# A change to a kernel

A Trainium2 kernel in Tile. Each change is traced through the code before it is run; then its result is given, and at the end why.

## The inputs

From the reference program:

~~~python
kernel_name = 'mk_macaron_d2_jaxref_r4_e44e8f'
~~~

The reference program's inputs, by name, type and shape:

~~~text
L0_attn_x: float32 [2, 2048, 256]
L0_attn_Wq: float32 [256, 256]
L0_attn_Wk: float32 [256, 256]
L0_attn_Wv: float32 [256, 256]
L0_attn_Wff: float32 [256, 256]
L0_attn_bff: float32 [256]
L0_ffn_gate_w: float32 [6, 256]
L0_ffn_gate_b: float32 [6]
L0_ffn_ew1: float32 [6, 256, 256]
L0_ffn_ew2: float32 [6, 256, 256]
L0_ffn_ew3: float32 [6, 256, 256]
L0_ffn_fc1: float32 [256, 256]
L0_ffn_fc2: float32 [256, 256]
L0_ffn_fc3: float32 [256, 256]
L1_attn_w_q: float32 [256, 256]
L1_attn_w_k: float32 [256, 256]
L1_attn_w_v: float32 [256, 256]
L1_attn_w_o: float32 [256, 256]
L1_attn_rel_emb: float32 [65, 16]
L1_ffn_wf: float32 [256, 256]
L1_ffn_uf: float32 [256, 256]
L1_ffn_bf: float32 [256]
L1_ffn_wi: float32 [256, 256]
L1_ffn_ui: float32 [256, 256]
L1_ffn_bi: float32 [256]
L1_ffn_wc: float32 [256, 256]
L1_ffn_uc: float32 [256, 256]
L1_ffn_bc: float32 [256]
L1_ffn_wo: float32 [256, 256]
L1_ffn_uo: float32 [256, 256]
L1_ffn_bo: float32 [256]
L1_ffn_in_c: float32 [256]
~~~

## The kernel

This version passes the check below. Parts that the changes do not touch are left out, as marked.

~~~python
from contextlib import ExitStack
import concourse.bass as bass
import concourse.tile as tile
from concourse import mybir
from concourse.bass import ds, ts
from concourse.bass_types import dram_disjoint_views
from concourse.masks import make_identity
from concourse._compat import with_exitstack
F32 = mybir.dt.float32
AF = mybir.ActivationFunctionType
ALU = mybir.AluOpType
AX = mybir.AxisListType
PSUM = bass.MemoryType.PSUM
DRAM = bass.MemoryType.DRAM
P = 128
B = 2
S = 2048
D = 256
H = 16
DH = 16
NT = B * S
NC = NT // P
TB = 512
NTB = NT // TB
CPB = TB // P
SB = S // TB
NKB = S // P
NE = 6
NF = NE + 1
G = 4
J = 4
BAND = 32
BW = P + BAND
UW = 288
MASKED = -1e30
EPS = 1e-5
@with_exitstack
def macaron_kernel(ctx: ExitStack, tc: tile.TileContext, t: dict, out: bass.AP):
    nc = tc.nc
    const = ctx.enter_context(tc.tile_pool(name="const", bufs=1))
    ident = const.tile([P, P], F32, name="ident")
# ... lines 42 to 53 stand in the diff
    def bank():
        return psum.tile([P, TB], F32, name="s")
    def tokens_slot():
        return slots.tile([P, CPB, D], F32, name="b")
    def features_slot():
        return slots.tile([P, 2, TB], F32, name="b")
    def pool(stack, name, bufs=1, side=None):
        return stack.enter_context(
            tc.tile_pool(name=name, bufs=bufs, side=side, reuse_waits="tile")
        )
    class Norm:
        def __init__(self):
            self.mv, self.rstd, self.xn, self.xnT = {}, {}, {}, {}
        def stat(self, b, c):
            if c == 0:
                self.mv[b] = small.tile([P, CPB, 2], F32, name="mv", bufs=NTB)
            st = small.tile([P, nc.vector.BN_STATS_DIM], F32, name="bnst")
            nc.vector.bn_stats(out=st, in_=x[:, b * CPB + c, :])
            nc.vector.bn_aggr(out=self.mv[b][:, c, :], in_=st)
        def root(self, b):
            ve = small.tile([P, CPB], F32, name="ve")
            nc.gpsimd.tensor_scalar_add(ve, self.mv[b][:, :, 1], EPS)
            self.rstd[b] = small.tile([P, CPB], F32, name="rstd", bufs=NTB)
# ... lines 77 to 81 left out
        def normal(self, b, engine, dst=None):
            self.xn[b] = tokens_slot() if dst is None else dst
            mv, rstd = self.mv.pop(b), self.rstd.pop(b)
            for c in range(CPB):
                engine.tensor_scalar(
                    self.xn[b][:, c, :], x[:, b * CPB + c, :], mv[:, c, 0:1],
                    rstd[:, c : c + 1], ALU.subtract, ALU.mult,
                )
        def turn(self, b):
            self.xnT[b] = features_slot()
            for kc in range(2):
                pt = bank()
                for c in range(CPB):
                    nc.tensor.transpose(pt[:, ts(c, P)], self.xn[b][:, c, ts(kc, P)], ident)
                nc.scalar.copy(self.xnT[b][:, kc, :], pt)
    def load(pool, name, src=None):
        src = t[name] if src is None else src
        w = pool.tile(list(src.shape), F32, name=name)
        nc.sync.dma_start(out=w, in_=src)
# ... lines 101 to 115 stand in the diff
                ps, lhsT=w[:, kc, cols], rhs=rhs[:, kc, :],
                start=start and kc == 0, stop=stop and kc == 1,
            )
    E_ = mybir.EngineType
    ENGINES = {E_.PE, E_.Activation, E_.DVE, E_.Pool, E_.SP}
# ... lines 121 to 123 left out
    EW = 3 * D
    dram0 = ctx.enter_context(tc.tile_pool(name="dram0", bufs=1, space=DRAM))
    places = [dram0.tile([NST * P, D], F32, name=f"places{h}") for h in range(2)]
    results = [dram0.tile([NST * P, D], F32, name=f"results{h}") for h in range(2)]
    views = [dram_disjoint_views(p_, 2 * HC) for p_ in places]
    def moe(w, ws, gate_w, gate_b, rev, tri, iota, z, behind, last, gathered):
        with ExitStack() as s:
            keep = pool(s, "moe_keep")
            sm = pool(s, "moe_sm")
            wk = pool(s, "moe_wk", 3)
            ones = keep.tile([P, P], F32, name="ones")
# ... lines 135 to 137 left out
            def norm(b):
                normal(b)
                if b not in xnT:
                    z.turn(b)
# ... lines 142 to 144 left out
            def normal(b):
                if b not in xn:
                    z.normal(b, nc.vector, keep.tile([P, CPB, D], F32, name=f"xn{b}"))
            def some(shape, name, dtype=F32):
                return sm.tile(shape, dtype, name=name)
            def route(h):
# ... lines 151 to 158 left out
                lgT = wk.tile([P, TB], F32, name="lgT", bufs=1)
                nc.scalar.copy(lgT, pg)
# ... lines 161 to 164 left out
                nc.vector.tensor_tensor(
                    prob.rearrange("p (j c) e -> p c j e", j=HB),
                    pl.rearrange("p (c j r) -> p c j r", c=CPB, j=HB)[:, :, :, 0:NE],
                    gate_b.rearrange("p (a o) e -> p a o e", o=1).to_broadcast([P, CPB, HB, NE]),
                    ALU.add,
# ... lines 170 to 178 left out
                for i in range(2):
                    src = prob if i == 0 else rest
# ... lines 181 to 198 left out
            def sort(h):
# ... lines 200 to 217 left out
                tiles = some([P, NE], "tiles")
# ... lines 219 to 229 left out
                row = some([P, 1, NE], "row")
# ... lines 231 to 237 left out
                at = place[h] = small.tile([P, 2 * HC], mybir.dt.int32, name="at", bufs=2)
# ... lines 239 to 288 left out
            def experts(exi, between):
# ... lines 290 to 297 left out
                def tile_in(n):
                    h, i = tiles[n]
                    if i % GROUP == 0:
                        k = min(GROUP, NST - i)
                        _, vs = nc.values_load_multi_w_load_instructions(
# ... lines 303 to 324 left out
                def turn(n):
                    ph = bank()
                    for kc in range(2):
                        nc.tensor.transpose(ph[:, ts(kc, P)], h_[n][:, ts(kc, P)], ident)
                    hT[n] = wk.tile([P, D], F32, name="hT")
                    nc.vector.tensor_copy(hT[n], ph[:, 0:D])
# ... lines 331 to 402 left out
            norm(4)
            norm(5)
# ... lines 405 to 411 left out
            norm(6)
            norm(7)
# ... lines 414 to 428 left out
            def rest(n):
                for _ in range(n):
                    c = next(chunks, None)
                    if c is not None:
# ... lines 433 to 442 left out
            if gathered is None:
# ... lines 444 to 446 left out
    HV = H // 2
    VW = DH + 1
    class Jobs(dict):
        def at(self, step, fn, *args):
            self.setdefault(step, []).append((fn, args))
        def run(self, step):
# ... lines 453 to 459 stand in the diff
            self.due = Jobs()
            self.mnegs = []
            for n in range(2):
# ... lines 463 to 471 stand in the diff
        def begin(self, unit):
            self.unit = unit
            self.due.run(unit)
            self.due.pop(unit, None)
# ... lines 476 to 485 stand in the diff
            if c == CPB - 1:
                self.norm.root(blk)
                self.norm.normal(blk, nc.gpsimd)
                self.add_bias(blk)
        def add_bias(self, blk):
            if self.bias is not None:
                xs = x[:, ts(blk, CPB), :]
                nc.gpsimd.tensor_tensor(xs, xs, self.bias.to_broadcast([P, CPB, D]), ALU.add)
        def ln_transpose(self, b, qc):
            self.norm.turn(b * SB + qc)
            del self.norm.xn[b * SB + qc]
        def xnT(self, b, qc):
            return self.norm.xnT[b * SB + qc]
        def values(self, v, wv, b, qc, half, row):
            w = HV * VW
            dst = v[:, :, 0:w].rearrange("p k (h d) -> p k h d", d=VW)
            pv = bank()
            for c in range(CPB):
                for kc in range(2):
                    nc.tensor.matmul(
                        pv[:, ts(c, P)], lhsT=self.xnT(b, qc)[:, kc, ts(c, P)],
                        rhs=wv[:, kc, ts(half, P)], start=kc == 0, stop=kc == 1,
                    )
            pv = pv.rearrange("p (k h d) -> p k h d", k=CPB, h=HV)
            if row is None:
                nc.scalar.copy(dst[:, :, :, 0:DH], pv)
            else:
                nc.vector.tensor_tensor(
                    dst[:, :, :, 0:DH], pv,
                    row.rearrange("p (o h d) -> p o h d", o=1, h=1)
                    .to_broadcast([P, CPB, HV, DH]), ALU.add,
                )
        def pad_values(self, v):
            w = HV * VW
            nc.scalar.activation(
                v[:, :, w:], ident[:, 0 : CPB * (DH - 1)].rearrange("p (k d) -> p k d", k=CPB),
                AF.Copy, scale=0.0,
            )
            nc.scalar.activation(
                v[:, :, 0:w].rearrange("p k (h d) -> p k h d", d=VW)[:, :, :, DH],
                ident[:, 0 : CPB * HV].rearrange("p (k h) -> p k h", k=CPB),
                AF.Copy, scale=0.0, bias=1.0,
            )
        def subtract(self, t):
# ... lines 530 to 535 left out
            nc.vector.tensor_tensor(self.q[t], self.q[t], pm, ALU.add)
        def gather(self, t, pv, parts, q0=0):
            part = self.wk.tile([P, TB], F32, name="part", bufs=parts + 2)
            nc.scalar.copy(part[:, q0:], pv[:, q0:])
# ... lines 540 to 543 left out
            self.later(1, nc.gpsimd.tensor_tensor, o, o, part[:, q0:], ALU.add)
        def divide(self, t, b, qc, g, own):
            if (b, qc) not in self.cn:
                self.cn[b, qc] = (
                    self.wk.tile([P, CPB, D], F32, name="cn") if own else tokens_slot()
# ... lines 549 to 552 left out
            po = po.rearrange("p (a j r) -> p a j r", a=CPB, j=J)
            r = self.wk.tile([P, CPB, J, 1], F32, name="r")
            nc.vector.reciprocal(r, po[:, :, :, DH : DH + 1])
            nc.vector.tensor_tensor(
                self.cn[b, qc][:, :, ts(g, J * DH)].rearrange("p a (j d) -> p a j d", j=J),
                po[:, :, :, 0:DH], r.to_broadcast([P, CPB, J, DH]), ALU.mult,
            )
        def outputs_T(self, b, qc):
            self.cT[b, qc] = features_slot()
            for kc in range(2):
# ... lines 563 to 567 left out
                nc.scalar.copy(self.cT[b, qc][:, kc, :], pt)
        def outputs(self, b, qc, half):
            po = bank()
            for c in range(2):
                for kc in range(2):
                    nc.tensor.matmul(
                        po[:, ts(c, D)], lhsT=self.cT[b, qc][:, kc, ts(half * 2 + c, P)],
                        rhs=self.wo[:, kc, :], start=kc == 0, stop=kc == 1,
                    )
            c0 = (b * SB + qc) * CPB
            xs = x[:, ds(c0 + half * 2, 2), :].rearrange("p c d -> p (c d)")
            nc.vector.tensor_tensor(xs, po, xs, ALU.add)
    dram1 = ctx.enter_context(tc.tile_pool(name="dram1", bufs=1, space=DRAM))
    dramp = ctx.enter_context(tc.tile_pool(name="dramp", bufs=2, space=DRAM))
    skew = []
    def fill_skew():
        with ExitStack() as s:
            fp = pool(s, "fill")
            fill = fp.tile([P, UW], F32, name="fill")
            nc.gpsimd.memset(fill[:, 0 : P + BAND], 0.0)
            nc.gpsimd.memset(fill[:, P + BAND :], MASKED)
            for n in range(2):
                u = dram1.tile([CPB * J, P * UW], F32, name=f"skew{n}")
                for m in range(CPB * J):
                    nc.sync.dma_start(out=u[m].rearrange("(r w) -> r w", w=UW), in_=fill)
# ... lines 593 to 620 stand in the diff
                    v[b, half] = vs[(2 * b + half) % 3]
                if 2 * b + half < 3:
                    z.pad_values(vs[2 * b + half][:, ts(qc, CPB), :])
# ... lines 624 to 636 stand in the diff
                qb, kc = u // SB, u % SB
                ps = bank()
                nc.tensor.matmul(
                    ps, lhsT=q[t][rows(j), ts(qb, P)], rhs=kT[b, g][rows(j), ts(kc, TB)],
                    start=True, stop=True,
                )
# ... lines 643 to 649 stand in the diff
                nc.tensor.matmul(
                    st, lhsT=kT[b, g][rows(j), ts(kb, P)], rhs=q[t][rows(j), :],
                    start=True, stop=True,
                )
                z.pTs[t, kb, j] = wk.tile([P, TB], F32, name="pT", bufs=8)
                nc.scalar.activation(z.pTs[t, kb, j], st, AF.Exp)
            def weighted(t, kb):
                b, qc, g = groups[t]
                pv = bank()
                for j in range(J):
                    h = (g % 2) * J + j
                    nc.tensor.matmul(
                        pv[rows(j), :], lhsT=v[b, g // 2][:, kb, ds(h * VW, 32)],
                        rhs=z.pTs.pop((t, kb, j)), start=True, stop=True,
                    )
                z.gather(t, pv, 4)
# ... lines 666 to 668 left out
            for t in range(NG):
                at(PER * t + 8, z.subtract, t)
            for b in range(B):
                first = b * SB * G * PER
                for qc in range(SB) if b else ():
                    for c in range(CPB):
                        at(first - 43 + 4 * qc + c, z.ln_stats, b, qc, c)
                    at(first - 37 + 4 * qc, z.ln_transpose, b, qc)
                for qc in range(0 if b else SB):
                    norm.xn.pop(qc)
                    at(-1, z.add_bias, qc)
                for g in range(0, G, 2):
                    for qc in range(SB):
                        at(first - 7 + PER * g + qc if b else -1, keys, b, g, qc)
                for half in range(2):
                    for qc in range(SB):
                        due = first + 1 + 16 * half + qc
                        at(due if b else -1, vals, b, half, qc)
            for t, (b, qc, g) in enumerate(groups):
                if t % 2 == 0:
                    at(PER * t - 2, queries, t)
                at(PER * t + 18, z.divide, t, b, qc, g, True)
                if g == G - 1:
# ... lines 692 to 695 left out
            for step, fn, *args in tail:
                at(PER * NG + step, fn, *args)
            for step in range(min(jobs), max(jobs) + 1):
                todo = jobs.get(step, [])
                for n in range(2):
# ... lines 701 to 703 left out
                    exps = 0 <= te < NG
# ... lines 705 to 716 left out
    def recurrence(w, norm, store, rest, normals, turns):
        with ExitStack() as s:
            keep = pool(s, "rec_keep")
            wk = pool(s, "rec_wk", 2)
# ... lines 721 to 741 left out
            def turn(cb):
                for step in range(2):
                    if step * SB + cb not in norm.xnT:
                        norm.turn(step * SB + cb)
                    norm.xn.pop(step * SB + cb)
            def xnT(cb, step):
                return norm.xnT[step * SB + cb]
            def gate(cb, step, m):
                g = {}
                for n, fn in GATES:
# ... lines 752 to 755 left out
                    bias = bias0[n] if step == 0 else w[f"b{n}"]
# ... lines 757 to 770 left out
            def final(cb):
                cu = wk.tile([P, CPB, D], F32, name="cu")
                for half in range(CPB // 2):
                    po = bank()
                    for c in range(2):
                        for kc in range(2):
                            nc.tensor.matmul(
                                po[:, ts(c, D)], lhsT=c2[cb][:, kc, ts(half * 2 + c, P)],
                                rhs=w["uo"][:, kc, :], start=kc == 0, stop=kc == 1,
                            )
                    nc.vector.tensor_tensor(
                        cu[:, ds(half * 2, 2), :], po.rearrange("p (c d) -> p c d", c=2),
                        w["bo"].to_broadcast([P, 2, D]), ALU.add,
                    )
                return cu
            def output(cb, step, half, cu):
                po = bank()
                for c in range(2):
                    for kc in range(2):
                        nc.tensor.matmul(
                            po[:, ts(c, D)], lhsT=xnT(cb, step)[:, kc, ts(half * 2 + c, P)],
                            rhs=w["wo"][:, kc, :], start=kc == 0, stop=kc == 1,
                        )
                hs = wk.tile([P, TB], F32, name="hs", bufs=3)
                nc.vector.tensor_tensor(
                    hs, po, cu[:, ds(half * 2, 2), :].rearrange("p c d -> p (c d)"), ALU.add
                )
                nc.scalar.activation(hs, hs, AF.Tanh)
                ch = (step * SB + cb) * CPB + half * 2
                xs = x[:, ch : ch + 2, :].rearrange("p c d -> p (c d)")
                nc.vector.scalar_tensor_tensor(xs, hs, 0.5, xs, ALU.mult, ALU.add)
                if store:
                    nc.sync.dma_start(out=x_out[:, ds(ch, 2), :], in_=x[:, ds(ch, 2), :])
# ... lines 804 to 810 left out
            turn(0)
# ... lines 812 to 815 left out
            turn(1)
            for cb in range(SB):
                if cb + 1 < SB:
# ... lines 819 to 821 left out
                if cb + 2 < SB:
# ... lines 823 to 825 left out
                if cb + 2 < SB:
                    turn(cb + 2)
                turns(cb)
                gate(cb, 1, 1)
                if cb:
                    outputs(cb - 1)
            outputs(SB - 1)
# ... lines 833 to 839 stand in the diff
                groups += [(b, 1, g) for g in range(G)]
                for g in range(0, G, 2):
# ... lines 842 to 848 stand in the diff
            for n in range(NBAND):
                a_ = z.keep.tile([P, P - BAND + CPB * J * BW], F32, name=f"band{n}")
                nc.gpsimd.memset(a_[:, 0 : P - BAND], 0.0)
                leads.append(a_)
            def tables(b, qc):
# ... lines 854 to 892 stand in the diff
            def vals(b, qc, half):
                v[b, qc, half] = vs[2 * qc + half]
                if b == 0:
                    z.pad_values(vs[2 * qc + half])
# ... lines 897 to 909 stand in the diff
                for qb in range(CPB):
                    nc.tensor.matmul(
                        pr[:, ts(qb, P)], lhsT=q[t][:, ts(qb, P)], rhs=relk,
                        start=True, stop=True,
                    )
                u = wk.tile([P, CPB * J, BAND], F32, name="s2", bufs=4)
                nc.scalar.copy(u.rearrange("p a d -> p (a d)"), pr)
# ... lines 917 to 920 left out
            def band_load(t):
                flat = skew[t % len(skew)]
                lead[t] = leads[t % NBAND]
                c = band[t] = lead[t][:, P - BAND :].rearrange(
                    "p (a j k) -> p a j k", a=CPB, j=J
                )
                nc.sync.dma_start(
# ... lines 928 to 930 left out
                    )[:, :, 0:BW],
# ... lines 932 to 936 left out
            def largest(t, qb, c, j):
# ... lines 938 to 941 left out
                m = mx[t][:, qb, j]
                def product(cols, c, k0, n):
                    nc.tensor.matmul(
                        ps[:, ds(cols, n)], lhsT=lhsT, rhs=kT[b, c, g][rows(j), ds(k0, n)],
                        start=True, stop=True,
                    )
                if c is not None:
                    n = min(TB, i * P - BAND - c * TB)
                    product(0, c, 0, n)
                    nc.vector.tensor_reduce(m[:, c : c + 1], ps[:, 0:n], AX.X, ALU.max)
                    return
                lo = 0
                if qb:
                    product(0, qc, qb * P - BAND, BW)
                    n = qb * P - BAND
                    product(BW, qc, 0, n)
                else:
                    if i:
                        product(0, qc - 1, TB - BAND, BAND)
                    else:
                        lo = BAND
                        if j == 0:
                            nc.vector.memset(band[t][:, 0, :, 0:BAND], MASKED)
                    product(BAND, qc, 0, P)
                at_ = band[t][:, qb, j, lo:]
                nc.vector.tensor_tensor_reduce(
                    out=at_, in0=ps[:, lo:BW], in1=at_, scale=1.0, scalar=3.0 * MASKED,
                    op0=ALU.add, op1=ALU.max, accum_out=m[:, qc : qc + 1],
                )
                if qb:
                    nc.vector.tensor_reduce(m[:, qc + 1 : qc + 2], ps[:, ds(BW, n)], AX.X, ALU.max)
                done[t, qb] = done.get((t, qb), 0) + 1
                if done[t, qb] < J:
# ... lines 975 to 986 stand in the diff
                nc.sync.dma_start(
                    out=pd[t][:, 0 : P * BW].rearrange("s (r m) -> r s m", m=BW),
                    in_=band[t].rearrange("p a j k -> p (a j) k"),
                )
            def key_blocks(qc):
# ... lines 992 to 995 left out
                near = [k0, k0 + 1, k0 + 2, k0 - 1, k0 + 3]
                order = []
                for k in near[:-1]:
                    order += [k] + far[:1]
                    far = far[1:]
                return order + near[-1:] + far
            def exp_bank(t, kb, j):
                if (t, kb, j) not in st:
                    st[t, kb, j] = bank()
                return st[t, kb, j]
            def exp_far(t, kb, j):
# ... lines 1007 to 1009 left out
                k = kT[b, kb // CPB, g][rows(j), ts(kb % CPB, P)]
                q0 = 0
                if qb >= -1:
                    q0 = (qb + 1) * P
                    if q0 < TB:
                        nc.tensor.matmul(
                            ps[0 : P - BAND, ds(q0, P)], lhsT=k[:, 0 : P - BAND],
                            rhs=q[t][rows(j), ds(q0, P)], start=True, stop=True,
# ... lines 1018 to 1020 left out
                if q0 < TB:
# ... lines 1022 to 1025 left out
            def exp_band(t, kb, j):
# ... lines 1027 to 1029 left out
                if qb >= 0:
                    nc.tensor.transpose(ps[:, ts(qb, P)], band[t][:, qb, j, BAND:], ident)
                if qb + 1 < CPB:
                    nc.tensor.transpose(
                        ps[:, ts(qb + 1, P)], lead[t][:, ds(((qb + 1) * J + j) * BW, P)], ident
                    )
            def exp(t, kb, j):
                q0 = max(0, kb - groups[t][1] * CPB) * P
                z.pTs[t, kb, j] = wk.tile([P, TB], F32, name="pT", bufs=8)
                nc.scalar.activation(z.pTs[t, kb, j][:, q0:], st.pop((t, kb, j))[:, q0:], AF.Exp)
            def weighted(t, kb):
                b, qc, g = groups[t]
                q0 = max(0, kb - qc * CPB) * P
                pv = bank()
                for j in range(J):
                    h = (g % 2) * J + j
                    nc.tensor.matmul(
                        pv[rows(j), q0:],
                        lhsT=v[b, kb // CPB, g // 2][:, kb % CPB, ds(h * VW, 32)],
                        rhs=z.pTs.pop((t, kb, j))[:, q0:], start=True, stop=True,
                    )
                z.gather(t, pv, 3, q0)
            def positions_load(t):
                wb[t] = wk.tile([P, CPB, J * BAND], F32, name="s2", bufs=4)
                nc.sync.dma_start(
                    out=wb[t].rearrange("p a (j d) -> p (a j) d", j=J),
                    in_=pd[t][:, 1 : 1 + P * (BW + 1)].rearrange("s (r m) -> r s m", m=BW + 1)[
                        :, :, 0:BAND
                    ],
                )
            def positions_exp(t):
                nc.scalar.activation(wb[t], wb[t], AF.Exp)
            def positions_T(t):
# ... lines 1063 to 1073 stand in the diff
                size = 2 * (qc + 1)
                start = Me[-1] + 1 if n else 0
                free = Es[n - NBAND] + (4 if groups[n - NBAND][1] else 2) if n >= NBAND else -9
                start = max(start, free + 5 - size)
                if n > 5 and n % 2 == 0:
                    start = max(start, Ee[n - 5] + 5)
                Ms.append(start)
                Me.append(start + size - 1)
                By.append(max(free, start - 3))
                start = Me[-1] + 2
                if n:
                    start = max(start, Ee[-1] + 1)
                Es.append(start)
                Ee.append(start + size - 1)
                Rs.append(start + 5)
            largest_at, exp_at, sends = Jobs(), Jobs(), Jobs()
            for n, (b, qc, g) in enumerate(groups):
                for i, piece in enumerate(pieces(qc)):
                    largest_at.at(Ms[n] + i // 2, None, n, *piece)
                for i, kb in enumerate(key_blocks(qc)):
                    exp_at.at(Es[n] + i // 2, None, n, kb)
            jobs = Jobs()
# ... lines 1096 to 1125 stand in the diff
            for n, (b, qc, g) in enumerate(groups):
                e = early[n - n % 2]
                by = max(By[n], e + (3 if e < 0 else 4))
                at(by, by_position, n)
                sends.at(2 * by + 3, band_load, n)
                sends.at(2 * Me[n] + 4, band_store, n)
                sends.at(2 * Es[n] + 3, positions_load, n)
                sends.at(2 * Es[n] + 6, positions_exp, n)
                at(Rs[n] - 1, positions_T, n)
                at(Rs[n], positions, n)
                end = max(Rs[n], Ee[n] + 1)
                at(end + 1, z.divide, n, b, qc, g, False)
                if g == G - 1:
# ... lines 1139 to 1144 left out
            for step in range(min(jobs), max(jobs) + 1):
                exps = [a for _, a in exp_at.get(step, ())]
                maxs = [a for _, a in largest_at.get(step, ())]
                todo = jobs.get(step, [])
                for n in range(2):
                    z.begin(2 * step + n)
                    sends.run(2 * step + n)
                    e = exps[n] if n < len(exps) else None
                    m = maxs[n] if n < len(maxs) else None
                    qb = e[1] - groups[e[0]][1] * CPB if e is not None else -2
                    if -1 <= qb < CPB - 1:
                        for j in range(J):
                            exp_band(*e, j)
                    for j in range(J):
                        if e is not None:
# ... lines 1160 to 1162 left out
                        if m is not None:
                            largest(*m, (j + 2) % J if e is not None else j)
                    if qb == CPB - 1:
                        for j in range(J):
# ... lines 1167 to 1172 left out
                    ready = [e] if e is not None else []
            z.finish()
    def load_all(stack, pool_, names):
        return {n: load(pool_, n) for n in names}
    def run_moe(norm, behind, last, loads, clear=False, gathered=None):
        with ExitStack() as s:
            wp = pool(s, "w0", side="right")
            gate_w, ws, gate_b, rev, tri, iota = (
                load(wp, n) for n in ("gate_w", "ws", "gate_b", "rev", "tri", "iota")
# ... lines 1182 to 1192 left out
            w = wp.tile([P, 2, NE * EW], F32, name="we")
# ... lines 1194 to 1197 left out
            return moe(
                w, ws, gate_w, gate_b, rev, tri, iota, norm, behind, last, gathered
            )
    def recurrence_weights(wp):
        return {
            n: load(wp, n)
            for n in (
                "wf", "uf", "wi", "ui", "wc", "uc", "wo", "uo", "bf", "bi", "bc", "bo", "in_c",
# ... lines 1206 to 1209 left out
    def layernorm_jobs(jobs, norm, b, i):
        for c in range(CPB):
            jobs.at(i + c, norm.stat, b, c)
        jobs.at(i + CPB, norm.root, b)
        jobs.at(i + CPB, norm.normal, b, nc.gpsimd)
        jobs.at(min(i + CPB + 3, NST + 1), norm.turn, b)
    with tc.manual_schedule(engines=ENGINES):
        n0, n1, n2, n3, n4, n5 = (Norm() for _ in range(6))
        with ExitStack() as s:
            wp = pool(s, "wa0")
            ahead = Jobs()
            for b in range(SB):
                layernorm_jobs(ahead, n1, b, HC + 4 + CPB * b)
            weights = []
            def loads0():
                weights.extend(load(wp, n) for n in ("a0_q", "a0_k", "a0_v", "a0_o", "a0_b"))
            run_moe(n0, ahead.run, nothing, loads0, clear=True)
            tail = []
            for b in range(3):
                tail += [(1 + 2 * b, n2.stats, b), (2 + 2 * b, n2.normal, b, nc.vector),
                         (3 + 2 * b, n2.turn, b)]
            tail.append((7, n2.stats, 3))
            attention0(n1, tail, *weights)
        with ExitStack() as s:
# ... lines 1234 to 1241 left out
                if c in (3, 7):
                    b = HB + c // CPB
                    n3.stats(b)
                    n3.normal(b, nc.vector)
            rest = run_moe(n2, ahead.run, last, loads1, gathered=pool(s, "gathered"))
# ... lines 1247 to 1258 stand in the diff
                    n4.stats(cb - 2)
                    n4.normal(cb - 2, nc.vector)
            def turns(cb):
                if cb > 1:
                    n4.turn(cb - 2)
# ... lines 1264 to 1266 left out
        for i, b in enumerate((0, SB)):
            tail += [(3 + 2 * i, n5.stats, b), (4 + 2 * i, n5.normal, b, nc.vector),
                     (5 + 2 * i, n5.turn, b)]
        attention1(n4, tail, a, relk, relv, kbias, dramp, skew)
        w1.close()
        with ExitStack() as s:
            recurrence(recurrence_weights(pool(s, "wr", side="right")), n5, True, nothing, nothing, nothing)
def _layout(i):
    import numpy as np
# ... lines 1276 to 1281 stand in the diff
    def expert(w1, w3, w2):
        return np.concatenate([kc(w1), kc(w3), kc(w2)], 2)
    ew = zip(i["L0_ffn_ew1"], i["L0_ffn_ew3"], i["L0_ffn_ew2"])
    o["we"] = np.concatenate([expert(*e) for e in ew], 2)
    o["ws"] = expert(i["L0_ffn_fc1"], i["L0_ffn_fc2"], i["L0_ffn_fc3"])
    o["gate_w"] = np.zeros((P, 2, 32), f)
    o["gate_w"][:, :, :NE] = kc(i["L0_ffn_gate_w"])
# ... lines 1289 to 1295 stand in the diff
        o[n] = kc(i[f"L1_ffn_{n}"])
# ... lines 1297 to 1318 stand in the diff
    for n, fn in (("cos", np.cos), ("sin", np.sin)):
        a = np.repeat(fn(ang).T, 2, axis=0)
        if n == "sin":
            a[0:DH:2] *= -1.0
        o[n] = np.tile(a, (P // DH, 1))
    return {n: np.ascontiguousarray(a) for n, a in o.items()}
def kernel(**inputs):
    import numpy as np
# ... lines 1327 to 1329 left out
    laid = _layout({n: np.asarray(a) for n, a in inputs.items()})
    arrays, t = {}, {}
    for n, a in laid.items():
        arrays[f"in_{n}"] = a
        t[n] = nc.dram_tensor(f"in_{n}", a.shape, mybir.dt.from_np(a.dtype), kind="ExternalInput").ap()
    out = nc.dram_tensor("out_0", (NT, D), F32, kind="ExternalOutput").ap()
# ... lines 1336 to 1338 left out
    return r.results[0]["out_0"].reshape(B, S, D)
~~~

## The check

Each version is built for the chip and then run in the instruction-level simulator with its race detector on. The run must end, and the outputs must be finite and agree with the reference within bounds. A version can fail by a data race, a semaphore race, a deadlock, NaN or inf, wrong values, a read of memory that it has not written, or a refusal by the build. The simulator fills memory that was never written with NaN and refuses most reads of bytes that still belong to an earlier tile. Tile gives a tile its slot at its first write; tiles of one tag take their slots in the order in which the code first writes them, while other ready work may be reordered; a deadlock over slots is found when the kernel is built.

## Change 1, to the kernel above

~~~diff
--- before.py
+++ after.py
@@ -42,12 +42,14 @@
     make_identity(nc, ident)
     mhalf = const.tile([P, CPB], F32, name="mhalf")
     nc.gpsimd.memset(mhalf, -0.5)
+    rowsel = const.tile([P, 4], F32, name="rowsel")
     xpool = ctx.enter_context(tc.tile_pool(name="xpool", bufs=1))
     x = xpool.tile([P, NC, D], F32, name="x")
     x_in = t["x"].rearrange("(c p) d -> p c d", p=P)
     x_out = out.rearrange("(c p) d -> p c d", p=P)
     for b in range(NTB):
         nc.sync.dma_start(out=x[:, ts(b, CPB), :], in_=x_in[:, ts(b, CPB), :])
+    nc.sync.dma_start(out=rowsel, in_=t["rowsel"])
     psum = ctx.enter_context(tc.tile_pool(name="psum", bufs=8, space=PSUM))
     slots = ctx.enter_context(tc.tile_pool(name="slots", bufs=8))
     small = ctx.enter_context(tc.tile_pool(name="small", bufs=3))
@@ -101,15 +103,10 @@
         return w
     def rows(j):
         return slice(32 * j, 32 * j + 32)
-    def spread(dst, src, i):
-        for j in range(J):
-            nc.sync.dma_start(
-                out=dst[32 * j : 32 * j + DH], in_=src[ds(64 * i + DH * j, DH), :]
-            )
-    def pad_keys(dst):
-        n = dst.shape[-1]
-        for j in range(J):
-            nc.sync.dma_start(out=dst[32 * j + DH : 32 * j + 32], in_=t["pads"][j, :, 0:n])
+    def part_rows(dst, src, i, bias):
+        nc.scalar.activation(
+            dst, src, AF.Identity, scale=rowsel[:, i : i + 1], bias=0.0 if bias is None else bias
+        )
     def mm2(ps, w, cols, rhs, start=True, stop=True):
         for kc in range(2):
             nc.tensor.matmul(
@@ -453,7 +450,7 @@
             for fn, args in self.get(step, ()):
                 fn(*args)
     class Pieces:
-        def __init__(self, s, name, norm, weights_o, bias, queries):
+        def __init__(self, s, name, norm, weights_o, bias):
             self.keep = pool(s, name + "_keep")
             self.wk = pool(s, name + "_wk", 2)
             self.norm, self.wo, self.bias = norm, weights_o, bias
@@ -463,9 +460,6 @@
                 m = self.keep.tile([P, CPB, J, 32], F32, name=f"mneg{n}")
                 nc.gpsimd.memset(m, 0.0)
                 self.mnegs.append(m)
-            self.qs = [
-                self.keep.tile([P, TB], F32, name=f"q{n}") for n in range(queries)
-            ]
             self.cn, self.cT, self.o, self.pTs, self.q = ({} for _ in range(5))
         def later(self, units, fn, *args):
             self.due.at(self.unit + units, fn, *args)
@@ -476,10 +470,8 @@
         def finish(self):
             for unit in sorted(self.due):
                 self.due.run(unit)
-        def clear_queries(self, t):
-            for i in range(2):
-                self.q[t + i] = self.qs[(t + i) % len(self.qs)]
-                nc.gpsimd.memset(self.q[t + i], 0.0)
+        def row(self, t):
+            return 0 if t % 2 else DH
         def ln_stats(self, b, qc, c):
             blk = b * SB + qc
             self.norm.stat(blk, c)
@@ -593,28 +585,21 @@
                 skew.append(u)
     def attention0(norm, tail, wq, wk_, wv, wo, bff):
         with ExitStack() as s:
-            z = Pieces(s, "a0", norm, wo, bff, 4)
+            z = Pieces(s, "a0", norm, wo, bff)
             kpool = pool(s, "a0_k", side="right")
             vpool = pool(s, "a0_v", side="right")
             wk, q = z.wk, z.q
             groups = [(b, qc, g) for b in range(B) for qc in range(SB) for g in range(G)]
+            nc.vector.tensor_scalar_mul(wq, wq, 1.0 / 16.0)
             NG = len(groups)
             kT, v, mx = {}, {}, {}
-            keep_k = [kpool.tile([P, S], F32, name=f"kT{n}") for n in range(5)]
-            padded = set()
             def keys(b, g, qc):
-                for i in range(2):
-                    n = (b * G + g + i) % 5
-                    kT[b, g + i] = keep_k[n]
-                    if (n, qc) not in padded:
-                        padded.add((n, qc))
-                        pad_keys(keep_k[n][:, ts(qc, TB)])
                 pk = bank()
                 mm2(pk, wk_, ts(g // 2, P), z.xnT(b, qc))
-                packed = wk.tile([P, TB], F32, name="packed")
-                nc.scalar.copy(packed, pk)
                 for i in range(2):
-                    spread(kT[b, g + i][:, ts(qc, TB)], packed, i)
+                    if qc == 0:
+                        kT[b, g + i] = kpool.tile([P, S], F32, name="kT", bufs=5)
+                    part_rows(kT[b, g + i][:, ts(qc, TB)], pk, i, rowsel[:, 2 + i : 3 + i])
             vs = [vpool.tile([P, NKB, HV * VW + DH - 1], F32, name=f"v{n}") for n in range(3)]
             def vals(b, half, qc):
                 if qc == 0:
@@ -624,13 +609,11 @@
                 z.values(v[b, half][:, ts(qc, CPB), :], wv, b, qc, half, None)
             def queries(t):
                 b, qc, g = groups[t]
-                z.clear_queries(t)
                 pq = bank()
                 mm2(pq, wq, ts(g // 2, P), z.xnT(b, qc))
-                packed = wk.tile([P, TB], F32, name="packed")
-                nc.scalar.activation(packed, pq, AF.Copy, scale=1.0 / 16.0)
                 for i in range(2):
-                    spread(q[t + i], packed, i)
+                    q[t + i] = wk.tile([P, TB], F32, name="q", bufs=4)
+                    part_rows(q[t + i], pq, i, None)
                     mx[t + i] = wk.tile([P, CPB * J, SB], F32, name="mx", bufs=4)
             def largest(t, u, j):
                 b, qc, g = groups[t]
@@ -643,7 +626,9 @@
                 nc.vector.tensor_reduce(mx[t][:, qb * J + j, kc : kc + 1], ps, AX.X, ALU.max)
                 if u == NKB - 1 and j == last_j:
                     m = z.mnegs[t % 2].rearrange("p a j r -> p (a j) r")
-                    nc.vector.tensor_reduce(m[:, :, DH], mx[t], AX.X, ALU.max, negate=True)
+                    nc.vector.tensor_reduce(
+                        m[:, :, z.row(t)], mx[t], AX.X, ALU.max, negate=True
+                    )
             def exponential(t, kb, j):
                 b, qc, g = groups[t]
                 st = bank()
@@ -833,7 +818,7 @@
             norm.xnT.clear()
     def attention1(norm, tail, w, relk, relv, kbias, dramp, skew):
         with ExitStack() as s:
-            z = Pieces(s, "a1", norm, w["o"], None, 6)
+            z = Pieces(s, "a1", norm, w["o"], None)
             wk, q = z.wk, z.q
             groups = []
             for b in range(B):
@@ -842,7 +827,7 @@
                     groups += [(b, qc, g + i) for qc in (2, 0) for i in range(2)]
                 groups += [(b, 3, g) for g in range(G)]
             NG = len(groups)
-            kT, v, mx, band, cos, sin, wb, wT, st, pd, lead = ({} for _ in range(11))
+            kT, v, mx, band, cos, sin, wb, st, pd, lead = ({} for _ in range(10))
             MX = SB + 1
             NBAND = 3
             leads = []
@@ -854,39 +839,41 @@
                 for d, n in ((cos, "cos"), (sin, "sin")):
                     d[b, qc] = wk.tile([P, TB], F32, name=n)
                     nc.sync.dma_start(out=d[b, qc], in_=t[n][:, ts(qc, TB)])
-            def rotate(wa, b, qc, g, bias):
+            def rotate(xa, wa, b, qc, g):
                 pa = bank()
                 mm2(pa, wa, ts(g // 2, P), z.xnT(b, qc))
-                xa = wk.tile([P, TB], F32, name="s2", bufs=4)
                 nc.scalar.copy(xa, pa)
                 xb = wk.tile([P, TB], F32, name="s2", bufs=4)
                 nc.vector.stream_shuffle(xb, xa, [i ^ 1 for i in range(32)])
-                e = nc.vector if step < 0 else nc.gpsimd
-                def turn():
-                    e.tensor_tensor(xa, xa, cos[b, qc], ALU.mult)
-                    e.tensor_tensor(xb, xb, sin[b, qc], ALU.mult)
-                    if bias is not None:
-                        e.tensor_scalar_add(xb, xb, bias)
-                    e.tensor_tensor(xa, xa, xb, ALU.add)
                 if step < 0:
-                    turn()
+                    nc.vector.tensor_tensor(xa, xa, cos[b, qc], ALU.mult)
+                    nc.vector.tensor_tensor(xb, xb, sin[b, qc], ALU.mult)
+                    nc.vector.tensor_tensor(xa, xa, xb, ALU.add)
                 else:
-                    z.later(1, turn)
-                return xa
-            keep_k, packed = {}, {}
-            for qc in range(1, SB):
-                for g in range(G):
-                    keep_k[qc, g] = z.keep.tile([P, TB], F32, name=f"kT{qc}{g}")
-            def keys(b, qc, g):
+                    op = nc.gpsimd.tensor_tensor
+                    z.later(1, op, xa, xa, cos[b, qc], ALU.mult)
+                    z.later(2, op, xb, xb, sin[b, qc], ALU.mult)
+                    z.later(3, op, xa, xa, xb, ALU.add)
+            packed = {}
+            def keys(b, qc, g, own):
                 if qc == 0:
                     pair = features_slot()
+                    kT[b, qc, g], kT[b, qc, g + 1] = pair[:, 0, :], pair[:, 1, :]
+                    packed[b, qc, g] = kT[b, qc, g + 1]
+                elif own:
+                    packed[b, qc, g] = wk.tile([P, TB], F32, name="s2", bufs=4)
+                else:
+                    packed[b, qc, g] = keys_tile(b, qc, g + 1)
+                rotate(packed[b, qc, g], w["k"], b, qc, g)
+            def keys_tile(b, qc, g):
+                if (b, qc, g) not in kT:
+                    kT[b, qc, g] = wk.tile([P, TB], F32, name="kT", bufs=12)
+                return kT[b, qc, g]
+            def keys_out(b, qc, g):
                 for i in range(2):
-                    k = kT[b, qc, g + i] = keep_k[qc, g + i] if qc else pair[:, i, :]
-                    if qc == 0 or b == 0:
-                        pad_keys(k)
-                packed[b, qc, g] = rotate(w["k"], b, qc, g, kbias)
-            def keys_out(b, qc, g, i):
-                spread(kT[b, qc, g + i], packed[b, qc, g], i)
+                    part_rows(
+                        keys_tile(b, qc, g + i), packed[b, qc, g], i, kbias[:, i : i + 1]
+                    )
             vs = [
                 z.keep.tile([P, CPB, HV * VW + DH - 1], F32, name=f"v{n}") for n in range(2 * SB)
             ]
@@ -897,13 +884,13 @@
                 z.values(v[b, qc, half], w["v"], b, qc, half, w["rel0_row"])
             def queries(t):
                 b, qc, g = groups[t]
-                z.clear_queries(t)
-                packed[t] = rotate(w["q"], b, qc, g, None)
                 for i in range(2):
+                    q[t + 1 - i] = wk.tile([P, TB], F32, name="q", bufs=6)
                     mx[t + i] = wk.tile([P, CPB, J, MX], F32, name="mx", bufs=2)
+                rotate(q[t + 1], w["q"], b, qc, g)
             def queries_out(t):
                 for i in range(2):
-                    spread(q[t + i], packed[t], i)
+                    part_rows(q[t + i], q[t + 1], i, None)
             def by_position(t):
                 b, qc, g = groups[t]
                 pr = bank()
@@ -975,12 +962,12 @@
                     return
                 mneg = z.mnegs[t % 2][:, qb]
                 nc.vector.tensor_reduce(
-                    mneg[:, :, DH], mx[t][:, qb, :, 0 : qc + 1 + (qb > 0)], AX.X, ALU.max,
+                    mneg[:, :, z.row(t)], mx[t][:, qb, :, 0 : qc + 1 + (qb > 0)], AX.X, ALU.max,
                     negate=True,
                 )
                 z.later(
                     1, nc.gpsimd.tensor_tensor, band[t][:, qb], band[t][:, qb],
-                    mneg[:, :, DH : DH + 1].to_broadcast([P, J, BW]), ALU.add,
+                    mneg[:, :, ds(z.row(t), 1)].to_broadcast([P, J, BW]), ALU.add,
                 )
             def band_store(t):
                 pd[t] = dramp.tile([CPB * J, P * (BW + 1) + 1], F32, name="pd")
@@ -1063,11 +1050,12 @@
                 pw = bank()
                 for qb in range(CPB):
                     nc.tensor.transpose(pw[:, ts(qb, P)], wb[t][:, qb, :], ident)
-                wT[t] = wk.tile([P, TB], F32, name="s2", bufs=4)
-                nc.vector.tensor_copy(wT[t], pw)
+                nc.vector.tensor_copy(wb[t].rearrange("p a d -> p (a d)"), pw)
             def positions(t):
                 pv = bank()
-                nc.tensor.matmul(pv, lhsT=relv, rhs=wT[t], start=True, stop=True)
+                nc.tensor.matmul(
+                    pv, lhsT=relv, rhs=wb[t].rearrange("p a d -> p (a d)"), start=True, stop=True
+                )
                 z.gather(t, pv, 3)
             Ms, Me, Es, Ee, Rs, By = ([] for _ in range(6))
             for n, (b, qc, g) in enumerate(groups):
@@ -1096,30 +1084,30 @@
             at = jobs.at
             index = {x_: n for n, x_ in enumerate(groups)}
             early = {
-                n: max(Ms[n] - 7, Ee[n - 5] + 1) if n > 5 else Ms[n] - 7 for n in range(0, NG, 2)
+                n: max(Ms[n] - 10, Ee[n - 5] + 1) if n > 5 else Ms[n] - 8 for n in range(0, NG, 2)
             }
             for n in range(NG):
                 at(Me[n] + 1, z.subtract, n)
             for n in early:
                 at(early[n], queries, n)
-                sends.at(2 * early[n] + (2 if early[n] < 0 else 5), queries_out, n)
+                sends.at(2 * early[n] + (2 if early[n] < 0 else 6), queries_out, n)
             for b in range(B):
                 for qc in range(SB):
                     f = Ms[index[b, max(qc, 1), 0]]
                     done_ = {2: 1, 3: 0}.get(qc)
-                    free = early[index[b, done_, G - 2]] if done_ is not None else f - 12
-                    at(max(f - 12, free), tables, b, qc)
+                    free = early[index[b, done_, G - 2]] + 2 if done_ is not None else f - 14
+                    at(max(f - 14, free), tables, b, qc)
                     if b or qc > 1:
                         for c in range(CPB):
-                            at(f - 15 + c, z.ln_stats, b, qc, c)
-                        at(f - 9, z.ln_transpose, b, qc)
+                            at(f - 17 + c, z.ln_stats, b, qc, c)
+                        at(f - 11, z.ln_transpose, b, qc)
                     for g in range(0, G, 2):
                         f = Ms[index[b, max(qc, 1), g]]
-                        at(f - 6 + (qc == 0), keys, b, qc, g)
-                        for i in range(2):
-                            last_ = Ee[index[b - 1, SB - 1, g + i]] if b and qc else -99
-                            due = 2 * (f - 6 + (qc == 0)) + (2 if f < 6 else 5)
-                            sends.at(max(due, 2 * last_ + 2), keys_out, b, qc, g, i)
+                        due = f - 7 if qc == 0 else f - 5 - (f < 6)
+                        out_ = 2 * due + (2 if f < 6 else 6)
+                        free = 2 * Ee[index[b - 1, SB - 1, g + 1]] + 2 if b and qc else out_
+                        at(due, keys, b, qc, g, 2 * due < free)
+                        sends.at(max(out_, free), keys_out, b, qc, g)
                     for half in range(2):
                         due = Es[index[b, max(qc, 1), 2 * half]] - 1 + (qc == 0)
                         at(due if b or qc > 1 or half else -2, vals, b, qc, half)
@@ -1247,12 +1235,16 @@
             w1 = ExitStack()
             wp = pool(w1, "w1", side="right")
             a = {n: load(wp, f"a1_{n}") for n in ("q", "k", "v", "o", "rel0_row")}
-            relk, relv, kbias = (load(wp, n) for n in ("relk", "relv", "rel0_col"))
+            relk, relv, rel0 = (load(wp, n) for n in ("relk", "relv", "rel0_col"))
+            kbias = wp.tile([P, 2], F32, name="kbias")
             fp = pool(s, "rel")
             relk0, relv0 = load(fp, "relk0"), load(fp, "relv0")
             def normals(cb):
                 if cb == 1:
                     nc.vector.tensor_scalar_mul(a["q"], a["q"], 0.25)
+                    nc.vector.scalar_tensor_tensor(
+                        kbias, rowsel[:, 0:2], rel0[:, 0:1], rowsel[:, 2:4], ALU.mult, ALU.add
+                    )
                     nc.vector.tensor_tensor(relk, relk, relk0, ALU.subtract)
                     nc.vector.tensor_tensor(relv, relv, relv0, ALU.subtract)
                 if cb > 1:
@@ -1276,6 +1268,9 @@
     f = np.float32
     def kc(w):
         return np.ascontiguousarray(w.T.reshape(2, P, w.shape[0]).transpose(1, 0, 2))
+    def pairs(w):
+        a = kc(w).reshape(P, 2, 2, 2, J, DH).transpose(0, 1, 2, 4, 3, 5)
+        return np.ascontiguousarray(a).reshape(P, 2, D)
     def col(v):
         return np.ascontiguousarray(v.reshape(2, P).T)
     o = {"x": i["L0_attn_x"].reshape(NT, D)}
@@ -1289,7 +1284,7 @@
     o["gate_b"] = np.broadcast_to(i["L0_ffn_gate_b"], (P, 1, NE))
     o["tri"] = np.triu(np.ones((P, P), f), 1)
     o["iota"] = np.broadcast_to(np.arange(NC + NE - 1, dtype=f), (P, NC + NE - 1))
-    o["a0_q"], o["a0_k"] = kc(i["L0_attn_Wq"]), kc(i["L0_attn_Wk"])
+    o["a0_q"], o["a0_k"] = pairs(i["L0_attn_Wq"]), pairs(i["L0_attn_Wk"])
     o["a0_v"], o["a0_o"] = kc(i["L0_attn_Wv"]), kc(i["L0_attn_Wff"])
     o["a0_b"] = np.broadcast_to(i["L0_attn_bff"], (P, 1, D))
     for n in ("wf", "uf", "wi", "ui", "wc", "uc", "wo", "uo"):
@@ -1297,22 +1292,26 @@
     for n in ("bf", "bi", "bc", "in_c"):
         o[n] = col(i[f"L1_ffn_{n}"])
     o["bo"] = np.broadcast_to(i["L1_ffn_bo"], (P, 1, D))
-    o["a1_q"], o["a1_k"] = kc(i["L1_attn_w_q"]), kc(i["L1_attn_w_k"])
+    o["a1_q"], o["a1_k"] = pairs(i["L1_attn_w_q"]), pairs(i["L1_attn_w_k"])
     o["a1_v"], o["a1_o"] = kc(i["L1_attn_w_v"]), kc(i["L1_attn_w_o"])
     rel = i["L1_attn_rel_emb"]
     near = rel[1 : BAND + 1]
-    relk, relk0 = np.zeros((P, P), f), np.zeros((P, P), f)
-    relv, relv0 = np.zeros((P, P), f), np.zeros((P, P), f)
-    rel0 = np.tile(rel[0], P // DH).reshape(P, 1)
+    relk, relk0, relv, relv0 = (np.zeros((P, P), f) for _ in range(4))
     for j in range(J):
         a = slice(32 * j, 32 * j + DH)
         d = slice(32 * j, 32 * j + BAND)
-        relk[a, d], relk0[a, d] = near.T, rel[0][:, None]
+        for n in range(2):
+            an = slice(32 * j + DH * n, 32 * j + DH * n + DH)
+            relk[an, d], relk0[an, d] = near.T, rel[0][:, None]
         relv[d, a], relv0[d, a] = near, rel[0][None, :]
+    rel0 = np.tile(rel[0], P // DH).reshape(P, 1)
     o["relk"], o["relk0"], o["relv"], o["relv0"], o["rel0_col"] = relk, relk0, relv, relv0, rel0
     o["a1_rel0_row"] = np.broadcast_to(rel[0], (P, DH))
-    o["pads"] = np.zeros((J, DH, S), f)
-    o["pads"][:, 0] = 1.0
+    rowsel = np.zeros((J, 2, DH, 4), f)
+    for n in range(2):
+        rowsel[:, n, :, n] = 1.0
+        rowsel[:, 1 - n, 0, 2 + n] = 1.0
+    o["rowsel"] = rowsel.reshape(P, 4)
     o["rev"] = np.broadcast_to(np.arange(NE, 0, -1, dtype=f), (P, 1, NE))
     inv = (f(1.0) / f(10000.0) ** (np.arange(0, DH, 2, dtype=f) / f(DH))).astype(f)
     ang = np.outer(np.arange(S, dtype=f), inv).astype(f)
~~~

### Trace

1. Hunks in order, no judgement.
- `rowsel` [P,4]: new const tile and DMA.
- `spread`/`pad_keys` become `part_rows`, an ACT Identity with column scale and bias.
- `Pieces` drops `qs`/`clear_queries` and gains `row(t)`.
- attention0: `wq` scaled in place; tags `kT` (5) and `q` (4) replace kept tiles; `packed` goes; `largest` writes the maximum at `z.row(t)`.
- attention1: `rotate` writes a given tile; tags `kT` (12) and `q` (6); `keys(own)`/`keys_out`; `wT` folded into `wb`; schedule times move.
- `kbias` becomes a computed [P,2].
- `_layout`: `pairs`, doubled `relk`, `rowsel`; `pads` goes.

2. Layout. `pairs` reshapes columns to (half, i, j, d) and emits (half, j, i, d), so PSUM row 32j+16i+d holds head i*4+j of the half. The old `spread` took source row 64i+16j+d to 32j+d: the same heads. `cos`, `sin` and `rel0` repeat every 16 rows, and the shuffle `i ^ 1` stays inside a pair, so rotation is unchanged. `v` is read by h = (g%2)*J+j, unchanged.

3. Maximum row. `rowsel[:, n, :, n] = 1` keeps half n; column 2+n is 1 at row 0 of the other half. For even g, keys hold rows 0–15 plus a one at row 16; `row(even)` is DH=16. For odd, the one is at row 0 and `row` is 0. t and g share parity, as groups come in pairs. `mnegs[t % 2]` therefore always writes the same row, and its others stay at the memset zero.
Does the doubled `relk` pick up the subtracted maximum? `by_position` runs before the band load that `largest` needs, while `subtract` is at Me+1. q's other half is still zero. Closed.

4. Operands. `part_rows` reads PSUM or SBUF on ACT with [P,1] scales; the Trainium skill gives ACT scale and bias as immediates or per-partition operands. `rowsel` is DMA-written before use. `kbias` is written in `normals(1)` from loaded `rel0` and `rowsel`, before attention1. `t["pads"]` has no remaining printed reader. `wq` is scaled before queries.

5. In-place order. `queries_out` i=0 writes q[t] from q[t+1], then i=1 masks q[t+1] over itself. `keys_out` does likewise: g first, then g+1, which is `packed` in the qc=0 and not-own cases. No source is destroyed early. First writes of tag `q` are q[t+1] then q[t]; each slot waits for an older tile. In `positions_T` all four transposes read `wb` before the copy overwrites it; pw is [P,512] and `wb` 4*128.

6. attention0 slots. Five `kT` tiles: batch 0 takes four, batch 1 g=0 the spare and g=1 the one freed after group 12. The old index (4+1)%5=0 had the same successor. Four `q` slots match the old four-deep ring.

7. attention1 schedule by hand, (Ms,Me,Es,Ee): n0 (0,3,5,8), n1 (4,7,9,12), n2 (8,11,13,16), n3 (12,15,17,20), n4 (16,21,23,28), n5 (22,27,29,34), n6 (28,29,35,36), n7 (30,31,37,38), n8 (32,37,39,44), n9 (38,43,45,50), n10 (44,45,51,52), n11 (46,47,53,54), n12 (48,55,57,64), n13 (56,63,65,72), n14 (64,71,73,80), n15 (72,79,81,88), n16 (80,83,89,92), n17 (84,87,93,96), n18 (88,91,97,100).

8. Queries. `early[0]`=-8 rotates at once, out at unit -14. `early[2]`=0: the Pool ops come at most 3 units after unit 1, so by unit 4; `queries_out` is at 6; `by_position(2)` is at step 5, unit 11. In general `by` ≥ e+4 (for e ≥ 0) gives `by_position` unit 2e+8 or later against 2e+6, and Ms ≥ Ee[n-5]+5 gives the same for the first `largest`. Closed.

9. Keys of batch 1. For (1,1,0): due 75, free 2*72+2=146, not own; out at 156, and its group starts at 160. For (1,1,2): f=88, due 83, free 2*88+2=178, own because 166<178; out at unit 178. But `largest` of n18 starts at unit 176. Does it read `kT[1,1,2]` undefined? The body of `pieces` is left out, but its order shows in the formula: n8 starts at unit 64 while its `band_load` is at 2*33+3=69, so the pieces with c None, which read `band`, cannot be first. The bound start+size ≥ free+5 fits four band pieces last. For n18 those begin at unit 180. Units 176–179 have c=0 and read `kT[1,0,2]`, out at 2*81+6=168. `sends.run` precedes `largest` inside a unit. Tight, but it closes on that inferred order.

10. `kT` tag. By 146 the six batch-0 tiles of g=0,1 are free; by 178 the other six are. First writes go (1,1,1), (1,1,0), then (1,1,2) and (1,1,3) at 178, then (1,2,·) after that. No slot is requested before its predecessors' last reads.

11. `cos`/`sin`, two slots. tables(0,2) is at max(16-14, 0+2)=2. Both old tiles still have readers: (0,0) for queries 6 and 10, and (0,1) for keys(0,1,2) at step 3. Is this a slot deadlock? The SP DMA waits for the Pool sin multiply, at unit 9 at the latest. Behind it on SP is `band_load(1)` at unit 5, whose band pieces begin near unit 12; Pool's band add for it comes later still. `band_store(0)` is at 10. The keys' PE, ACT and DVE work at units 6–7 precedes `largest(1)` at unit 8. `s2` then holds at most u(1), the keys' xa and xb and one remnant, within four. SP is delayed without a cycle. Tables(0,2) is used by keys at step 11.
Tables(0,3) is at max(34, 35+2)=37, after queries 10 at step 35. Tables(1,2) is at 84 against keys at 83: the same harmless wait.

12. Slots tag `b`, eight. Around step 69: two pairs, xnT(0,3), cn(0,3) and two xn make 6, and a turn adds one before freeing one. Around 84–87: three pairs (batch 0's first freed at 72), two xnT, cn(0,3), xn(1,2) and its xnT make 8 briefly. It fits.

13. Space: `kT` 12 tiles and `q` 6 replace equal kept tiles; `packed` goes. No growth of note.

14. No fault is found. The riskiest access is group 18's read of `kT[1,1,2]`, written at unit 178 and closed by the band pieces starting at unit 180; next is the early tables DMA, which waits without a cycle. The forecast is a pass, with residual doubt over slot waits in omitted lines.

Verdict before the run: it passes the check (chance of passing: 75 in 100).

### Result

The version passed the check.

## Why change 1 passed

A near version deadlocked:

~~~text
DeadlockException: Deadlock detected!
Tile s2_31543 (needed by I-31544, InstTensorCopy from kernel.py::896) is waiting for a slot of tag 's2' (without tag= or offset=, a tile's tag is its name) of pool 'a1_wk' (bufs=4); all of that tag's slots are held by s2_31402, s2_31479, s2_31481, s2_31536.
Tile s_31616 (needed by I-31617, InstMatmult from kernel.py::1002) is waiting for a slot of tag 's' (without tag= or offset=, a tile's tag is its name) of pool 'psum' (bufs=8); all of that tag's slots are held by s_31538, s_31546, s_31556, s_31558, s_31560, s_31562, s_31597, s_31604.
[cut]
~~~

From that version to this one (the hunks that bear on the fault; one other is left out):

~~~diff
--- before.py
+++ after.py
@@ -840,8 +840,7 @@
                     d[b, qc] = wk.tile([P, TB], F32, name=n)
                     nc.sync.dma_start(out=d[b, qc], in_=t[n][:, ts(qc, TB)])
-            def rotate(wa, b, qc, g):
+            def rotate(xa, wa, b, qc, g):
                 pa = bank()
                 mm2(pa, wa, ts(g // 2, P), z.xnT(b, qc))
-                xa = wk.tile([P, TB], F32, name="s2", bufs=4)
                 nc.scalar.copy(xa, pa)
                 xb = wk.tile([P, TB], F32, name="s2", bufs=4)
@@ -856,16 +855,24 @@
                     z.later(2, op, xb, xb, sin[b, qc], ALU.mult)
                     z.later(3, op, xa, xa, xb, ALU.add)
-                return xa
             packed = {}
-            def keys(b, qc, g):
-                packed[b, qc, g] = rotate(w["k"], b, qc, g)
+            def keys(b, qc, g, own):
                 if qc == 0:
                     pair = features_slot()
-                    for i in range(2):
-                        kT[b, qc, g + i] = pair[:, i, :]
-            def keys_out(b, qc, g, i):
-                if qc:
-                    kT[b, qc, g + i] = wk.tile([P, TB], F32, name="kT", bufs=12)
-                part_rows(kT[b, qc, g + i], packed[b, qc, g], i, kbias[:, i : i + 1])
+                    kT[b, qc, g], kT[b, qc, g + 1] = pair[:, 0, :], pair[:, 1, :]
+                    packed[b, qc, g] = kT[b, qc, g + 1]
+                elif own:
+                    packed[b, qc, g] = wk.tile([P, TB], F32, name="s2", bufs=4)
+                else:
+                    packed[b, qc, g] = keys_tile(b, qc, g + 1)
+                rotate(packed[b, qc, g], w["k"], b, qc, g)
+            def keys_tile(b, qc, g):
+                if (b, qc, g) not in kT:
+                    kT[b, qc, g] = wk.tile([P, TB], F32, name="kT", bufs=12)
+                return kT[b, qc, g]
+            def keys_out(b, qc, g):
+                for i in range(2):
+                    part_rows(
+                        keys_tile(b, qc, g + i), packed[b, qc, g], i, kbias[:, i : i + 1]
+                    )
             vs = [
                 z.keep.tile([P, CPB, HV * VW + DH - 1], F32, name=f"v{n}") for n in range(2 * SB)
@@ -878,11 +885,11 @@
             def queries(t):
                 b, qc, g = groups[t]
-                packed[t] = rotate(w["q"], b, qc, g)
                 for i in range(2):
+                    q[t + 1 - i] = wk.tile([P, TB], F32, name="q", bufs=6)
                     mx[t + i] = wk.tile([P, CPB, J, MX], F32, name="mx", bufs=2)
+                rotate(q[t + 1], w["q"], b, qc, g)
             def queries_out(t):
                 for i in range(2):
-                    q[t + i] = wk.tile([P, TB], F32, name="q", bufs=6)
-                    part_rows(q[t + i], packed[t], i, None)
+                    part_rows(q[t + i], q[t + 1], i, None)
             def by_position(t):
                 b, qc, g = groups[t]
@@ -1044,9 +1051,10 @@
                 for qb in range(CPB):
                     nc.tensor.transpose(pw[:, ts(qb, P)], wb[t][:, qb, :], ident)
-                wT[t] = wk.tile([P, TB], F32, name="s2", bufs=4)
-                nc.vector.tensor_copy(wT[t], pw)
+                nc.vector.tensor_copy(wb[t].rearrange("p a d -> p (a d)"), pw)
             def positions(t):
                 pv = bank()
-                nc.tensor.matmul(pv, lhsT=relv, rhs=wT[t], start=True, stop=True)
+                nc.tensor.matmul(
+                    pv, lhsT=relv, rhs=wb[t].rearrange("p a d -> p (a d)"), start=True, stop=True
+                )
                 z.gather(t, pv, 3)
             Ms, Me, Es, Ee, Rs, By = ([] for _ in range(6))
@@ -1077,5 +1085,5 @@
             index = {x_: n for n, x_ in enumerate(groups)}
             early = {
-                n: max(Ms[n] - 7, Ee[n - 5] + 1) if n > 5 else Ms[n] - 7 for n in range(0, NG, 2)
+                n: max(Ms[n] - 10, Ee[n - 5] + 1) if n > 5 else Ms[n] - 8 for n in range(0, NG, 2)
             }
             for n in range(NG):
@@ -1088,17 +1096,17 @@
                     f = Ms[index[b, max(qc, 1), 0]]
                     done_ = {2: 1, 3: 0}.get(qc)
-                    free = early[index[b, done_, G - 2]] if done_ is not None else f - 12
-                    at(max(f - 12, free), tables, b, qc)
+                    free = early[index[b, done_, G - 2]] + 2 if done_ is not None else f - 14
+                    at(max(f - 14, free), tables, b, qc)
                     if b or qc > 1:
                         for c in range(CPB):
-                            at(f - 15 + c, z.ln_stats, b, qc, c)
-                        at(f - 9, z.ln_transpose, b, qc)
+                            at(f - 17 + c, z.ln_stats, b, qc, c)
+                        at(f - 11, z.ln_transpose, b, qc)
                     for g in range(0, G, 2):
                         f = Ms[index[b, max(qc, 1), g]]
-                        at(f - 6 + (qc == 0), keys, b, qc, g)
-                        for i in range(2):
-                            last_ = Ee[index[b - 1, SB - 1, g + i]] if b and qc else -99
-                            due = 2 * (f - 6 + (qc == 0)) + (2 if f < 6 else 6)
-                            sends.at(max(due, 2 * last_ + 2), keys_out, b, qc, g, i)
+                        due = f - 7 if qc == 0 else f - 5 - (f < 6)
+                        out_ = 2 * due + (2 if f < 6 else 6)
+                        free = 2 * Ee[index[b - 1, SB - 1, g + 1]] + 2 if b and qc else out_
+                        at(due, keys, b, qc, g, 2 * due < free)
+                        sends.at(max(out_, free), keys_out, b, qc, g)
                     for half in range(2):
                         due = Es[index[b, max(qc, 1), 2 * half]] - 1 + (qc == 0)
~~~

The likeliest break is tag `s2`, four slots shared by rotation scratch, by_position's `u` and `wb`.

In the near version a rotation took two `s2` tiles, and `xa` lived until `queries_out` or `keys_out`. `positions_T` also took a new `s2` tile, `wT`. Counting from the hunk header, kernel.py::896 is `nc.scalar.copy(u.rearrange("p a d -> p (a d)"), pr)`. All four slots were held. Ids s2_31479 and s2_31481 are spaced like `xa`, its copy, then `xb`; s_31538 fits the bank `pr` that this copy drains. These pairings are likely, not named.

The copy blocks ACT. `part_rows`, which ends `xa`, and `positions_exp`, on the way to ending `wb`, are also ACT work. `tc.manual_schedule(engines=ENGINES)` makes ACT issue its instructions in the order written, so where they follow the copy the slots of `xa` and `wb` cannot return; banks then run out as well.

Here `rotate(q[t + 1], w["q"], b, qc, g)` works in the destination, as do the qc=0 and not-`own` keys. In those rotations only `xb` needs `s2`, and its last reader is on Pool (on DVE before step 0); `own` keys still take two `s2` tiles. `nc.vector.tensor_copy(wb[t].rearrange("p a d -> p (a d)"), pw)` removes `wT`, and queries and keys were re-timed. The code's in-place writes and the message's slot count decide it. Which edit alone would suffice is not run.

On a chip. No chip run of this version is shown, and a pass in the simulator leaves that open.

The trace in hindsight. The forecast was right. Step 5 came closest, proving the in-place rotation and the `wb` overwrite safe, but treated them only as overwrite hazards, not as the slots they save.

Step 11 counted `s2` once, near step 3; later overlaps were not counted, and its "one remnant" was a guess. It also named only keys at step 11 as users of tables(0,2), though `early[4]` = 16 - 8 = 8 makes queries(4) the earlier reader.

Step 9 rested on the left-out order of `pieces`, and step 12 on rough slot counts. The pass settles those doubts, and the SP wait of step 11, for this build.

To carry over. When a change shares a small tag among scratch, staging and output tiles, count its holders wherever rotations overlap by_position and positions, and check whether each holder's last reader queues behind the instruction waiting for a slot on the same engine.
